# Sharing the transposed first-half output rows among Vector, Scalar and GpSimd engines during the second half's gate/up phase

A Trainium2 kernel in raw Bass, reviewed for correctness before it was run.

## The reference

~~~python
import numpy as np
import jax
import jax.numpy as jnp
def _softmax(x, axis=-1):
    return jax.nn.softmax(x, axis=axis)
def _gelu(x):
    return jax.nn.gelu(x, approximate=True)
def _silu(x):
    return jax.nn.silu(x)
def _sigmoid(x):
    return jax.nn.sigmoid(x)
def _layernorm(x, axis=-1, eps=1e-05):
    m = jnp.mean(x, axis=axis, keepdims=True)
    v = jnp.var(x, axis=axis, keepdims=True)
    return (x - m) / jnp.sqrt(v + eps)
def _scatter_add(tgt, idx, src, axis=0):
    return tgt.at[idx].add(src)
def _segment_sum(src, seg, n):
    return jax.ops.segment_sum(src, seg, n)
kernel_name = 'mk_prb_d1_jaxref_r4_3f738c'
def setup_inputs(seed: int=0):
    np.random.seed(seed)
    _w = jnp.asarray
    def _L0_attn_setup():
        import jax, jax.numpy as jnp
        import numpy as np
        HIDDEN = 1024
        N_HEADS = 32
        N_KV_HEADS = 8
        HEAD_DIM = HIDDEN // N_HEADS
        N_REP = N_HEADS // N_KV_HEADS
        KV_DIM = N_KV_HEADS * HEAD_DIM
        def _kaiming_uniform(key, out_f, in_f):
            bound = 1.0 / np.sqrt(in_f)
            return jax.random.uniform(key, (out_f, in_f), jnp.float32, -bound, bound)
        def bitnet_linear(x, weight, scale_param):
            s = jnp.maximum(jnp.mean(jnp.abs(weight), axis=1), 1e-08)
            binary_w = jnp.sign(weight / s[:, None])
            y = jnp.einsum('bsi,oi->bso', x, binary_w)
            y = y * (s * scale_param)[None, None, :]
            return jnp.nan_to_num(y, nan=0.0, posinf=1000000.0, neginf=-1000000.0)
        key = jax.random.key(seed)
        ks = jax.random.split(key, 5)
        return {'hidden_states': jax.random.normal(ks[0], (1, 512, HIDDEN), jnp.float32), 'q_weight': _kaiming_uniform(ks[1], HIDDEN, HIDDEN), 'q_scale': jnp.ones((HIDDEN,), jnp.float32), 'k_weight': _kaiming_uniform(ks[2], KV_DIM, HIDDEN), 'k_scale': jnp.ones((KV_DIM,), jnp.float32), 'v_weight': _kaiming_uniform(ks[3], KV_DIM, HIDDEN), 'v_scale': jnp.ones((KV_DIM,), jnp.float32), 'o_weight': _kaiming_uniform(ks[4], HIDDEN, HIDDEN), 'o_scale': jnp.ones((HIDDEN,), jnp.float32)}
    _L0_attn_in = _L0_attn_setup()
    def _L0_ffn_setup():
        import jax, jax.numpy as jnp
        import numpy as np
        GROUP_SIZE = 128
        def dequantize(imatrix, scales, zeros, group_size, out_dtype):
            rs = jnp.repeat(scales, group_size, axis=0)
            rz = jnp.repeat(zeros, group_size, axis=0)
            return ((imatrix.astype(rs.dtype) - rz.astype(rs.dtype)) * rs).astype(out_dtype)
        key = jax.random.key(seed)
        ks = jax.random.split(key, 10)
        H, I, G = (1024, 3584, GROUP_SIZE)
        B, S = (4, 512)
        x = jax.random.normal(ks[0], (B, S, H), dtype=jnp.float32)
        gate_w = jax.random.randint(ks[1], (H, I), 0, 16, dtype=jnp.int32)
        gate_z = jax.random.randint(ks[2], (H // G, I), 0, 16, dtype=jnp.int32)
        gate_s = jax.random.uniform(ks[3], (H // G, I), dtype=jnp.float32) * 0.01
        up_w = jax.random.randint(ks[4], (H, I), 0, 16, dtype=jnp.int32)
        up_z = jax.random.randint(ks[5], (H // G, I), 0, 16, dtype=jnp.int32)
        up_s = jax.random.uniform(ks[6], (H // G, I), dtype=jnp.float32) * 0.01
        down_w = jax.random.randint(ks[7], (I, H), 0, 16, dtype=jnp.int32)
        down_z = jax.random.randint(ks[8], (I // G, H), 0, 16, dtype=jnp.int32)
        down_s = jax.random.uniform(ks[9], (I // G, H), dtype=jnp.float32) * 0.01
        return {'x': x, 'gate_w': gate_w, 'gate_z': gate_z, 'gate_s': gate_s, 'up_w': up_w, 'up_z': up_z, 'up_s': up_s, 'down_w': down_w, 'down_z': down_z, 'down_s': down_s}
    _L0_ffn_in = _L0_ffn_setup()
    _d = {'L0_attn_hidden_states': _L0_attn_in['hidden_states'], 'L0_attn_q_weight': _L0_attn_in['q_weight'], 'L0_attn_q_scale': _L0_attn_in['q_scale'], 'L0_attn_k_weight': _L0_attn_in['k_weight'], 'L0_attn_k_scale': _L0_attn_in['k_scale'], 'L0_attn_v_weight': _L0_attn_in['v_weight'], 'L0_attn_v_scale': _L0_attn_in['v_scale'], 'L0_attn_o_weight': _L0_attn_in['o_weight'], 'L0_attn_o_scale': _L0_attn_in['o_scale'], 'L0_ffn_gate_w': _L0_ffn_in['gate_w'], 'L0_ffn_gate_z': _L0_ffn_in['gate_z'], 'L0_ffn_gate_s': _L0_ffn_in['gate_s'], 'L0_ffn_up_w': _L0_ffn_in['up_w'], 'L0_ffn_up_z': _L0_ffn_in['up_z'], 'L0_ffn_up_s': _L0_ffn_in['up_s'], 'L0_ffn_down_w': _L0_ffn_in['down_w'], 'L0_ffn_down_z': _L0_ffn_in['down_z'], 'L0_ffn_down_s': _L0_ffn_in['down_s']}
    _x0 = _d['L0_attn_hidden_states']
    _d['L0_attn_hidden_states'] = jax.random.normal(jax.random.fold_in(jax.random.key(seed), 1), (2, 1024, 1024), dtype=_x0.dtype)
    del _x0
    return _d
def reference(L0_attn_hidden_states, L0_attn_q_weight, L0_attn_q_scale, L0_attn_k_weight, L0_attn_k_scale, L0_attn_v_weight, L0_attn_v_scale, L0_attn_o_weight, L0_attn_o_scale, L0_ffn_gate_w, L0_ffn_gate_z, L0_ffn_gate_s, L0_ffn_up_w, L0_ffn_up_z, L0_ffn_up_s, L0_ffn_down_w, L0_ffn_down_z, L0_ffn_down_s):
    def _L0_attn_ref(hidden_states, q_weight, q_scale, k_weight, k_scale, v_weight, v_scale, o_weight, o_scale):
        import jax, jax.numpy as jnp
        import numpy as np
        HIDDEN = 1024
        N_HEADS = 32
        N_KV_HEADS = 8
        HEAD_DIM = HIDDEN // N_HEADS
        N_REP = N_HEADS // N_KV_HEADS
        KV_DIM = N_KV_HEADS * HEAD_DIM
        def _kaiming_uniform(key, out_f, in_f):
            bound = 1.0 / np.sqrt(in_f)
            return jax.random.uniform(key, (out_f, in_f), jnp.float32, -bound, bound)
        def bitnet_linear(x, weight, scale_param):
            s = jnp.maximum(jnp.mean(jnp.abs(weight), axis=1), 1e-08)
            binary_w = jnp.sign(weight / s[:, None])
            y = jnp.einsum('bsi,oi->bso', x, binary_w)
            y = y * (s * scale_param)[None, None, :]
            return jnp.nan_to_num(y, nan=0.0, posinf=1000000.0, neginf=-1000000.0)
        b, s, _ = hidden_states.shape
        q = bitnet_linear(hidden_states, q_weight, q_scale)
        k = bitnet_linear(hidden_states, k_weight, k_scale)
        v = bitnet_linear(hidden_states, v_weight, v_scale)
        q = q.reshape(b, s, N_HEADS, HEAD_DIM).transpose(0, 2, 1, 3)
        k = k.reshape(b, s, N_KV_HEADS, HEAD_DIM).transpose(0, 2, 1, 3)
        v = v.reshape(b, s, N_KV_HEADS, HEAD_DIM).transpose(0, 2, 1, 3)
        k = jnp.repeat(k, N_REP, axis=1)
        v = jnp.repeat(v, N_REP, axis=1)
        scores = jnp.einsum('bhqd,bhkd->bhqk', q, k) / np.sqrt(HEAD_DIM)
        attn = jax.nn.softmax(scores, axis=-1)
        out = jnp.einsum('bhqk,bhkd->bhqd', attn, v)
        out = out.transpose(0, 2, 1, 3).reshape(b, s, HIDDEN)
        return bitnet_linear(out, o_weight, o_scale)
    def _L0_ffn_ref(x, gate_w, gate_z, gate_s, up_w, up_z, up_s, down_w, down_z, down_s):
        import jax, jax.numpy as jnp
        import numpy as np
        GROUP_SIZE = 128
        def dequantize(imatrix, scales, zeros, group_size, out_dtype):
            rs = jnp.repeat(scales, group_size, axis=0)
            rz = jnp.repeat(zeros, group_size, axis=0)
            return ((imatrix.astype(rs.dtype) - rz.astype(rs.dtype)) * rs).astype(out_dtype)
        dt = x.dtype
        gate_proj = dequantize(gate_w, gate_s, gate_z, GROUP_SIZE, dt)
        up_proj = dequantize(up_w, up_s, up_z, GROUP_SIZE, dt)
        down_proj = dequantize(down_w, down_s, down_z, GROUP_SIZE, dt)
        gate = jax.nn.silu(jnp.dot(x, gate_proj))
        up = jnp.dot(x, up_proj)
        return jnp.dot(gate * up, down_proj)
    x = L0_attn_hidden_states
    xn = _layernorm(x, axis=-1)
    x = x + _L0_attn_ref(xn, L0_attn_q_weight, L0_attn_q_scale, L0_attn_k_weight, L0_attn_k_scale, L0_attn_v_weight, L0_attn_v_scale, L0_attn_o_weight, L0_attn_o_scale) + _L0_ffn_ref(xn, L0_ffn_gate_w, L0_ffn_gate_z, L0_ffn_gate_s, L0_ffn_up_w, L0_ffn_up_z, L0_ffn_up_s, L0_ffn_down_w, L0_ffn_down_z, L0_ffn_down_s)
    return x
_drawn_inputs = setup_inputs
def setup_inputs(seed=0):
    import zlib
    import numpy as np
    out = dict(_drawn_inputs(seed))
    spreads = {'L0_attn_q_scale': (1.0, 0.6),
     'L0_attn_k_scale': (1.0, 0.6),
     'L0_attn_v_scale': (1.0, 0.6),
     'L0_attn_o_scale': (1.0, 0.6)}
    factors = {'L0_attn_q_weight': 8.0,
     'L0_attn_k_weight': 8.0,
     'L0_attn_v_weight': 8.0,
     'L0_attn_o_weight': 8.0}
    for name, (base, spread) in spreads.items():
        noise = np.random.default_rng([zlib.crc32(name.encode()), seed]).standard_normal(out[name].shape)
        drawn = base * np.exp(spread * noise) if base else spread * noise
        out[name] = jnp.asarray(drawn.astype(out[name].dtype))
    for name, factor in factors.items():
        out[name] = (out[name] * factor).astype(out[name].dtype)
    return out
~~~

## The kernel before

This version passed the check below.

Parts that the change does not touch are left out, as marked.

~~~python
import concourse.bass as bass
from concourse import mybir
from contextlib import ExitStack
P = 128
T, H = 2048, 1024
S = 1024
KT = H // P
I = 3584
IT = I // P
PAIRS = IT // 2
D = 32
FQ, FK = 8, 2
NC = T // 512
NX = T // P
EPS = 1e-5
FMAX = 3.4028234663852886e38
XS = 256.0
QB = 4096.0
MU = 16384.0
UNITS, STEPS = 32, 512
LEAD = 25
TILES = 3 * IT
HALVES = 2
RING = 4
FLOOR = 2.0 ** -60
FIRST_WEIGHTS = 28
ADD_BEHIND = {4 + (9 * m + 1) // 2: FIRST_WEIGHTS + m for m in range(TILES - FIRST_WEIGHTS)}
RMAX = bass.bass_isa.ReduceOp.max
# ... lines 29 to 32 left out
EARLY_ROWS = [(2, p, h) for p in (10, 11) for h in range(2)] + [(3, p, h) for p in range(9) for h in range(2)] + [(3, p, 0) for p in range(9, 12)]
EARLY = len(EARLY_ROWS)
def early_row(c, p, h):
    return [EARLY_ROWS.index((c, p, h))] if (c, p, h) in EARLY_ROWS else []
def prob_slot(e):
    return (e + 2) % 8
def by_vector(u, hp):
    return u == UNITS - 1 and hp == 1
OUTPUTS = 2 * 2 * FQ
WO_GROUPS = ((0, 2), (2, 5), (5, 8))
def wo_group(k):
    return [a <= k < b for a, b in WO_GROUPS].index(True)
GU_VISITS = 8 * IT
DN_VISITS = 2 * 2 * IT
HALF_VISITS = GU_VISITS + DN_VISITS
TURNS = (1, 2)
# ... lines 49 to 52 left out
DN_BLOCKS = 2 * (IT // 4)
HALF_BLOCKS = IT + DN_BLOCKS
# ... lines 55 to 76 left out
def layer_kernel(nc, x, wq, sq, wk, sk, wv, sv, wo, so, gw, gz, gs, uw, uz, us, dw, dz, ds, out, zscr, wscr, yscr, kscr, vscr, rscr):
    f32, f16, i32 = mybir.dt.float32, mybir.dt.float16, mybir.dt.int32
    ALU = mybir.AluOpType
    ACT = mybir.ActivationFunctionType
    AX = mybir.AxisListType.X
    add, sub, mult, amin, amax, iseq = ALU.add, ALU.subtract, ALU.mult, ALU.min, ALU.max, ALU.is_equal
    ctx = ExitStack()
    with ctx:
        def sb(name, shape, dt=f32):
            return ctx.enter_context(nc.sbuf_tensor(name, shape, dt))
        def sem(name):
            return ctx.enter_context(nc.semaphore(name))
        xT = sb("xT", [P, 2, 2, KT, S], f16)
        zone = sb("zone", [P, 139 * 256])
        zone_a = zone[:, 0:64 * 256]
        zone_b = zone[:, 64 * 256:139 * 256]
        def view(zone, kb, words, dt=f32):
            v = zone[:, kb * 256:kb * 256 + words]
            return v if dt == f32 else v.bitcast(dt)
        x_all = view(zone_a, 0, 16384).rearrange("p (b n c) -> p b n c", b=2, n=16)
# ... lines 97 to 119 left out
        vst = view(zone_b, 68, 512).rearrange("p (n k d) -> p n k d", n=2, k=8)
        duo = [view(zone_b, kb, 1024) for kb in (64, 70, 8)]
        zone_d = zone_b[:, 74 * 256:75 * 256]
        mxs = zone_d[:, 0:64].rearrange("p (n h c) -> p n h c", n=2, h=2)
        mtop = zone_d[:, 64:80]
        ones = zone_d[:, 80:112]
        dcp = zone_d[:, 112:144].rearrange("p (n c) -> p n c", n=2)
        woT = view(zone_b, 20, 4096, f16).rearrange("p (k c) -> p k c", k=FQ)
        woraw = [view(zone_b, kb, 1024) for kb in (0, 12, 44, 48, 52, 12, 44, 8)]
        wosg = view(zone_b, 16, 1024, f16).rearrange("p (n c) -> p n c", n=2)
        yo2 = view(zone_b, 0, 1024).rearrange("p (n c) -> p n c", n=2)
        fino = view(zone_b, 4, 1024, i32).rearrange("p (n c) -> p n c", n=2)
        ro = view(zone_b, 36, 2048).rearrange("p (n c) -> p n c", n=4)
        snat = view(zone_b, 20, 1024)
        snat_g = snat[0:IT, :].rearrange("t (g c) -> t g c", g=KT)
        snat_u = snat[32:32 + IT, :].rearrange("t (g c) -> t g c", g=KT)
        snat_d = snat[64:64 + IT, :]
        hT = view(zone, 0, 28672, f16).rearrange("p (t h c) -> p t h c", t=IT, h=2)
        ring = view(zone, 112, 4096, f16).rearrange("p (n c) -> p n c", n=RING)
        sil = view(zone, 128, 2048).rearrange("p (n c) -> p n c", n=2)
        def x_half(hf):
            return xT[:, hf].rearrange("p h k t -> p (h k t)").bitcast(f32)
        znat = x_half(1)[0:IT, 0:3072].bitcast(i32)
        zf16 = x_half(1)[0:IT, 3072:4608].bitcast(f16)
        def sums(hf, oh):
            return x_half(hf)[:, 4096 * oh:4096 * oh + 4096].rearrange("p (o c) -> p o c", o=4)
        def rows(hf, n):
            if hf == 0:
                return view(zone, 96 + 8 * (n % 2), 2048).rearrange("p (b c) -> p b c", b=4)
            return x_half(0)[:, 2048 * n:2048 * n + 2048].rearrange("p (b c) -> p b c", b=4)
        id32 = sb("id32", [P, P])
        id16 = sb("id16", [P, P], f16)
        zone_c = sb("zone_c", [P, 768])
        bn = zone_c[:, 0:NX * 12].rearrange("p (n c) -> p n c", n=NX)
        mask = zone_c[:, 256:768]
        mrow = zone_c[0:16, 0:256].bitcast(f16).rearrange("p (n h c) -> p n h c", n=2, h=2)
        tab = zone_c[:, 0:IT * 16].rearrange("p (t m g) -> p t m g", t=IT, m=2)
        dtab = zone_c[:, IT * 16:IT * 24].rearrange("p (t o) -> p t o", t=IT)
        cmx = zone_c[:, IT * 24:IT * 26].rearrange("p (t m) -> p t m", t=IT)
        sm = sb("sm", [P, 274])
        def cols(a, n):
            return sm[:, a:a + n]
        ssum, spar, cc = cols(0, 20), cols(20, 20), cols(40, 20)
        mv = cols(60, 32).rearrange("p (n c) -> p n c", n=NX)
        ve, sd_, rs, t4 = cols(92, 4), cols(96, 4), cols(100, 4), cols(104, 4)
        fl, mark = cols(108, NX), cols(124, NX)
        cm, cmr, fac, gam = cols(140, 3), cols(143, 3), cols(146, 3), cols(149, 1)
        pmx, pmr, pmr2 = (cols(190 + 28 * j, 28) for j in range(3))
        inv = view(zone_b, 12, 448).rearrange("p (t m g) -> p t m g", t=IT, m=2)
        dinv = view(zone_b, 12, 224).rearrange("p (t o) -> p t o", t=IT)
        few = zone_b[:, 12 * 256 + 448:12 * 256 + 896].bitcast(i32)
        flo = zone_b[:, 12 * 256 + 896:12 * 256 + 960]
        own = zone_b[:, 12 * 256 + 960:12 * 256 + 1024]
        diag = zone_b[0:2 * IT, 16 * 256:16 * 256 + 2 * IT]
        cmt = sm[0:2 * IT, 60:61]
        ps = ctx.enter_context(nc.psum_tensor("ps", [P, 8, 512], f32))
        def bank16(b):
            return ps[:, b, :].bitcast(f16)
        def turn_bank(i):
            return 2 if i in (1, 3) else 6
        def output_bank(n):
            return n % 4 if n < 12 else n % 6 if n < 36 else 3 + n % 3 if n < 46 else 6 + n % 2
        def output_before(n):
            same = [m for m in range(n) if output_bank(m) == output_bank(n)]
            return same[-1] if same else None
        def attention_bank(n):
            return n % 2 if n < 16 else 6 + n % 2
        names = """x_first0 x_first1 x_first2 x_first3 x_in1 x_in2 x_in3 w_in0 w_in1 w_in2 w_in3 w_in4 w_in5 w_in6 w_in7 par_in snat_in znat_in z_out ident sgn_done abs_done wT_pe wT_out wTv_out
            stat_ok std_ok norm_ok xc_ok h_ok l_ok xh_pe xl_pe xh_out xl_out xlv_out snat_pe z_ok cmx_ok cmt_pe dg_ok pmr_pe pmr_ok
            cm_ok cmr_ok fac_ok chain
            qkv_pe y_ok mask_ok r_ok h2_ok lq_ok v_pe v_out
            kv_out q_in0 q_in1 q_in2 m_in0 m_in1 m_in2 k_in0 k_in1 v_in0 v_in1 const_ok
            s_pe max_ok top_ok m_pe mrow_ok sumv_ok tab_ok st_pe exp_ok pv_pe dn_pe sum_ok ev_ok evd_ok
            dc_in0 dc_in1 rc_ok rs_out rb_in0 rb_in1 mu_ok oh_ok ol_ok
            first0 first1 first2 first3 preset0 preset1 preset2 preset3 weights0 weights1 weights2 weights3 wgu_in0 wgu_in1 wd_in evb_ok
            wo_in0 wo_in1 wo_in2 wo_in3 wosgn_ok woabs_ok woT_pe woT_out co_ok o_pe yo_ok ro_ok acc_ok
            y_out0 y_out1 y_out2 y_out3 wr_in0 wr_in1 wr_in2 wr_in3
            first_pe second_pe act_ok dve_ok hi_ok lo_ok add_ok y_in0 y_in1 y_in2 y_in3 xr_in0 xr_in1 turn_pe turn_ok out_ok""".split()
        s = {n: sem(n) for n in names}
        WSRC = [(wq, i * P) for i in range(FQ)] + [(wk, i * P) for i in range(FK)] + [(wv, i * P) for i in range(FK)]
        NW = len(WSRC)
        QKV = [10, 11] + list(range(10))
        def channels(c, p):
            return QKV[p] if c < NC - 1 else ([10, 11, 8, 9] + list(range(8)))[p]
        def wait_sum(engine, u, j, hp):
            if by_vector(u, hp):
                engine.wait_ge(s["sumv_ok"], j + 1)
            elif u == UNITS - 1:
                engine.wait_ge(s["sum_ok"], duo_of(u, 0, 0) + j + 1)
            else:
                engine.wait_ge(s["sum_ok"], duo_of(u, j, hp) + 1)
        def by_dve(k):
            return k % 2 == 1 and k >= 7
        def wait_weights(engine, k):
            if by_dve(k):
                engine.wait_ge(s["wTv_out"], (k - 5) // 2)
            else:
                engine.wait_ge(s["wT_out"], k + 1 if k < 7 else k // 2 + 4)
        def wait_low_parts(engine, n):
            engine.wait_ge(s["xlv_out"], min(n, 2) if n < 4 else 3)
            if n >= 3:
                engine.wait_ge(s["xl_out"], 1 if n < 5 else n - 3)
        block = ctx.enter_context(nc.Block())
        @block.sync
        def _(sp):
            def load_x(c):
                for i in range(4 * c, 4 * c + 4):
                    b, r0 = i // 8, (i % 8) * P
# ... lines 228 to 343 left out
                if k == 14 and u + 3 < UNITS:
                    sp.wait_ge(s["st_pe"], 32 * u + 32)
                    load_q(u + 3)
                    if u % 2 == 1:
                        load_k(u // 2 + 2)
            def load_block(k):
                hf, j, buf = k // HALF_BLOCKS, k % HALF_BLOCKS, k % RING
                if j < IT:
                    src = wscr[j, 0:2, :, :].rearrange("m p c -> p m c")
                    dst = ring[:, buf, :].rearrange("p (m c) -> p m c", m=2)
                else:
                    oh, q = (j - IT) // (IT // 4), (j - IT) % (IT // 4)
                    src = wscr[4 * q:4 * q + 4, 2, :, 512 * oh:512 * oh + 512].rearrange("t p c -> p t c")
                    dst = ring[:, buf, :].rearrange("p (t c) -> p t c", t=4)
                if k >= RING:
                    sp.wait_ge(s["second_pe"], block_visit(k - RING) + 1)
                sp.dma_start(dst, src).then_inc(s[f"wr_in{buf}"], 16)
            def store_y(n):
                ot, b, s2 = n % 16 // 2, n // 16, n % 2
                sp.wait_ge(s["acc_ok"], n + 1)
                sp.dma_start(yscr[ot, :, b * S + s2 * 512:b * S + s2 * 512 + 512], ro[:, n % 4, :]).then_inc(s[f"y_out{n % 4}"], 16)
            def load_sums(hf, oh):
                src = yscr[4 * oh:4 * oh + 4, :, hf * S:(hf + 1) * S].rearrange("o p c -> p o c")
                sp.dma_start(sums(hf, oh), src).then_inc(s[f"y_in{2 * hf + oh}"], 16)
            def rows_of(of, hf, n):
                oh, th = n // 2, n % 2
                return of[hf, 512 * th:512 * th + 512, 512 * oh:512 * oh + 512].rearrange("(b p) c -> p b c", p=P)
            def load_rows(hf, n):
                sp.dma_start(rows(hf, n), rows_of(x, hf, n)).then_inc(s[f"xr_in{n % 2}"], 16)
            def store_rows(hf, n):
                sp.wait_ge(s["turn_ok"], 4 * (4 * hf + n) + 4)
                sp.dma_start(rows_of(out, hf, n), rows(hf, n)).then_inc(s["out_ok"], 16)
            def store_blocks(n):
                for b in range(4):
                    sp.wait_ge(s["turn_ok"], 4 * (4 + n) + b + 1)
                    sp.dma_start(rows_of(out, 1, n)[:, b, :], rows(1, n)[:, b, :]).then_inc(s["out_ok"], 16)
            sp.wait_ge(s["pv_pe"], round_of(UNITS - 1, 5) + 1)
            wait_sum(sp, UNITS - 1, 2, 1)
            load_wo(2)
            sp.wait_ge(s["pv_pe"], round_of(UNITS - 1, 6) + 1)
            wait_sum(sp, UNITS - 1, 3, 0)
            load_wo(3)
            wait_sum(sp, UNITS - 1, 3, 1)
            load_wo(4)
            sp.wait_ge(s["wosgn_ok"], 2)
            sp.wait_ge(s["woabs_ok"], 2)
            load_wo(5)
            for n in range(OUTPUTS):
                if n == 1:
                    compact_sums(UNITS - 1)
                elif n == 2:
                    store_inverse(UNITS - 1)
                elif n == 4:
                    spread_inverse(UNITS - 1)
                elif n == 3:
                    sp.wait_ge(s["wosgn_ok"], 3)
                    sp.wait_ge(s["woabs_ok"], 3)
                    load_wo(6)
                elif n == 5:
                    sp.wait_ge(s["dn_pe"], 4 * UNITS)
                    load_wo(7)
                elif n == 12:
                    for j in range(4):
                        sp.wait_ge(s[f"weights{j}"], 16 * (TILES // 4))
                    sp.wait_ge(s["wosgn_ok"], 5)
# ... lines 409 to 426 left out
            def turn_rows(j, n):
                sp.wait_ge(s["second_pe"], dn_visit(0, 1, IT - 1, 1) + 1)
                load_rows(0, n)
                load_rows(0, n + 1)
# ... lines 431 to 433 left out
                store_rows(0, n + 1)
                sp.wait_ge(s["out_ok"], 16 * (n + 2))
            turn_rows(TURNS[0], 0)
            turn_rows(TURNS[1], 2)
            for k in range(gu_block(1, 8), dn_block(1, 0, 0) + RING):
                load_block(k)
# ... lines 440 to 445 left out
            for n in range(4):
                store_blocks(n)
            sp.wait_ge(s["out_ok"], 16 * (4 + 16))
        @block.gpsimd
        def _(pool):
            nc.gpsimd.memset(id32[:], 0.0).then_inc(s["ident"], 1)
            nc.gpsimd.memset(id16[:], 0.0).then_inc(s["ident"], 1)
            pool.wait_ge(s["ident"], 2)
            for m in (id32, id16):
                nc.gpsimd.affine_select(out=m[:], in_=m[:], compare_op=ALU.not_equal, fill=1.0, base=0,
                                        pattern=[[-1, P]], channel_multiplier=1).then_inc(s["ident"], 1)
            pool.wait_ge(s["cm_ok"], 1)
            nc.gpsimd.partition_all_reduce(cmr, cm, P, RMAX).then_inc(s["cmr_ok"], 1)
            def add_weights(n):
                t, m = n // 3, n % 3
                if n < FIRST_WEIGHTS:
                    pool.wait_ge(s[f"first{n % 4}"], 16 * (n // 4 + 1))
                else:
                    pool.wait_ge(s[f"preset{n % 4}"], 16 * ((n - FIRST_WEIGHTS) // 4 + 1))
                if m < 2:
                    src = (gw, uw)[m].rearrange("(g p) i -> p g i", p=P)[:, :, t * P:(t + 1) * P]
                    dst = wscr[t, m, :, :].rearrange("p (g c) -> p g c", g=KT)
                else:
                    src, dst = dw[t * P:(t + 1) * P, :], wscr[t, m, :, :]
                nc.gpsimd.dma_start(dst, src, accum_op=add, max_dma_last_dim=4096).then_inc(s[f"weights{n % 4}"], 16)
            def preset_first(n):
                t, m = n // 3, n % 3
                nc.gpsimd.dma_start(wscr[t, m, :, :], zscr[t, m, :].partition_broadcast(P)).then_inc(s[f"first{n % 4}"], 16)
            pool.wait_ge(s["z_out"], 16)
            for n in range(4):
                preset_first(n)
            for n in range(FIRST_WEIGHTS):
                if n >= 4:
                    pool.wait_ge(s[f"weights{n % 4}"], 16 * (n // 4))
                add_weights(n)
                if n + 4 < FIRST_WEIGHTS:
                    preset_first(n + 4)
            pool.wait_ge(s["kv_out"], 32)
            nc.gpsimd.memset(kst[96:98, :, :], MU).then_inc(s["const_ok"], 1)
            pool.wait_ge(s["const_ok"], 1)
            nc.gpsimd.memset(ones, 1.0).then_inc(s["const_ok"], 1)
            def add_pair(u, j, hp):
                n, e = duo_of(u, j, hp), 16 * u + 4 * j + hp
                pool.wait_ge(s["exp_ok"], 2 * (e + 3))
                if n == 2:
                    pool.wait_ge(s["kv_out"], 64)
                if n >= 3:
                    pool.wait_ge(s["dn_pe"], (n - 3) // 2 + 1)
                nc.gpsimd.tensor_tensor(duo[n % 3], prob[:, prob_slot(e), :], prob[:, prob_slot(e + 2), :], add).then_inc(s["sum_ok"], 1)
            def divide(u):
                pool.wait_ge(s[f"rb_in{u % 2}"], 64 * (u // 2 + 1))
                nc.gpsimd.tensor_tensor(num[:, u % 2, :], num[:, u % 2, :], den[:, u % 2, :], mult).then_inc(s["mu_ok"], 1)
            def tail_of(u):
                pool.wait_ge(s["oh_ok"], u + 1)
                c0 = 512 * (u % 2)
                nc.gpsimd.tensor_tensor(qz[:, u // 2, 1, c0:c0 + 512], num[:, u % 2, :], qz[:, u // 2, 0, c0:c0 + 512], sub
                                        ).then_inc(s["ol_ok"], 1)
            for u in range(UNITS):
                for j in range(4):
                    for hp in range(2):
                        if not by_vector(u, hp):
                            add_pair(u, j, hp)
                        n = duo_of(u, j, hp)
                        if n in ADD_BEHIND:
                            add_weights(ADD_BEHIND[n])
                    if u >= 2 and j == 0:
                        divide(u - 2)
                    if u >= 2 and j == 2:
                        tail_of(u - 2)
            for u in range(UNITS - 2, UNITS):
                divide(u)
                tail_of(u)
            for j in range(4):
                pool.wait_ge(s[f"y_out{j}"], 16 * (OUTPUTS // 4))
            def split_hidden(hf, t):
                n = IT * hf + t
                pool.wait_ge(s["dve_ok"], gu_visit(hf, t, KT - 1) + 1)
                nc.gpsimd.tensor_copy(hT[:, t, 0, :], sil[:, t % 2, :]).then_inc(s["hi_ok"], 1)
                pool.wait_ge(s["hi_ok"], n + 1)
                nc.gpsimd.tensor_tensor(hT[:, t, 1, :], sil[:, t % 2, :], hT[:, t, 0, :], sub).then_inc(s["lo_ok"], 1)
            def add_attention(hf, oh, s2):
                pool.wait_ge(s["act_ok"], dn_visit(hf, oh, IT - 1, s2) + 1)
                pool.wait_ge(s[f"y_in{2 * hf + oh}"], 16)
                to = sums(hf, oh)[:, 2 * s2, :]
                nc.gpsimd.tensor_tensor(to, to, sil[:, s2, :], add).then_inc(s["add_ok"], 1)
            for hf in range(HALVES):
                for t in range(IT):
                    if hf == 1 and t == 24:
                        pool.wait_ge(s["out_ok"], 16 * 4)
                    split_hidden(hf, t)
                for oh in range(2):
                    for s2 in range(2):
                        add_attention(hf, oh, s2)
        @block.scalar
        def _(act):
            A = nc.scalar.activation
            def evac_high(i):
                act.wait_ge(s["xh_pe"], i + 1)
                if i == 8:
                    act.wait_ge(s["z_out"], 16)
                A(xT[:, i // 8, 0, :, (i % 8) * P:(i % 8 + 1) * P], bank16(turn_bank(i)).rearrange("p (k c) -> p k c", k=KT),
                  ACT.Copy).then_inc(s["xh_out"], 1)
            def evac_low(i):
                act.wait_ge(s["xl_pe"], i + 1)
                A(xT[:, i // 8, 1, :, (i % 8) * P:(i % 8 + 1) * P], bank16(turn_bank(i) + 1).rearrange("p (k c) -> p k c", k=KT),
                  ACT.Copy).then_inc(s["xl_out"], 1)
            def signs(k):
                act.wait_ge(s[f"w_in{k % 8}"], 16 * (k // 8 + 1))
                if k >= 2:
                    act.wait_ge(s["wT_pe"], k - 1)
                A(wsg[:, k % 2, :], wraw[:, k % 8, :], ACT.Sign).then_inc(s["sgn_done"], 1)
            def evac_weights(k):
                f = QKV[k]
                assert not by_dve(k)
                act.wait_ge(s["wT_pe"], k + 1)
                A(wT[:, :, f * P:(f + 1) * P], bank16(4 + k % 2).rearrange("p (k c) -> p k c", k=KT),
                  ACT.Copy).then_inc(s["wT_out"], 1)
            def deviation(c):
                act.wait_ge(s["stat_ok"], c + 1)
                A(sd_, ve, ACT.Sqrt).then_inc(s["std_ok"], 1)
            def high(i):
# ... lines 567 to 735 left out
                elif n == 1:
                    evacuate_sums(UNITS - 1)
                elif n == 8:
                    head_of(UNITS - 1)
            act.wait_ge(s["tab_ok"], 1)
            def act_gate(hf, t, g):
                v, s2 = gu_visit(hf, t, g), t % 2
                pair = ps[:, 4 * s2:4 * s2 + 2, :]
                act.wait_ge(s["first_pe"], v + 1)
                if g < KT - 1:
                    A(pair, pair, ACT.Copy, scale=tab[:, t, 0, g:g + 1]).then_inc(s["act_ok"], 1)
                else:
                    if IT * hf + t >= 2:
                        act.wait_ge(s["lo_ok"], IT * hf + t - 1)
                    if t < 2 and hf == 1:
                        act.wait_ge(s["add_ok"], 4)
                    A(sil[:, s2, :].rearrange("p (a c) -> p a c", a=2), pair, ACT.Silu,
                      scale=tab[:, t, 0, g:g + 1]).then_inc(s["act_ok"], 1)
            def act_down(hf, oh, it, s2):
                o = 4 * oh + 2 * s2
                pair = ps[:, 4 * s2:4 * s2 + 2, :]
                act.wait_ge(s["first_pe"], dn_visit(hf, oh, it, s2) + 1)
                if it < IT - 1:
                    A(pair, pair, ACT.Copy, scale=dtab[:, it, o:o + 1]).then_inc(s["act_ok"], 1)
                else:
                    act.wait_ge(s["lo_ok"], IT * (hf + 1))
                    if oh:
                        act.wait_ge(s["add_ok"], 4 * hf + s2 + 1)
                    A(sil[:, s2, :].rearrange("p (a c) -> p a c", a=2), pair, ACT.Copy,
                      scale=dtab[:, it, o:o + 1]).then_inc(s["act_ok"], 1)
            for hf in range(HALVES):
                for j in range(PAIRS):
                    for g in range(KT):
                        for s2 in range(2):
                            act_gate(hf, 2 * j + s2, g)
                for oh in range(2):
                    for it in range(IT):
                        for s2 in range(2):
                            act_down(hf, oh, it, s2)
        @block.vector
        def _(dve):
            V = nc.vector
            ch = Tally(s["chain"])
            def settle():
                dve.wait_ge(s["chain"], ch.value())
            def magnitude(k):
                f = QKV[k]
                dve.wait_ge(s[f"w_in{k % 8}"], 16 * (k // 8 + 1))
                V.tensor_reduce(ssum[:, f:f + 1], wraw[:, k % 8, :], AX, add,
                                apply_absolute_value=True).then_inc(s["abs_done"], 1)
            def moments(tiles):
                for i in tiles:
                    ch.inc(V.bn_stats(bn[:, i, 0:6], x_tile(i)[:, 0:2, :]))
                    ch.inc(V.bn_stats(bn[:, i, 6:12], x_tile(i)[:, 2:4, :]))
            def statistics(c):
                settle()
                for i in range(4 * c, 4 * c + 4):
                    ch.inc(V.bn_aggr(mv[:, i, :], bn[:, i, :]))
                settle()
                b4 = slice(4 * c, 4 * c + 4)
                V.tensor_scalar(ve, mv[:, b4, 1], EPS, None, add).then_inc(s["stat_ok"], 1)
                ch.inc(V.tensor_scalar(fl[:, b4], mv[:, b4, 1], 0.0, 0.0, mult, iseq))
                ch.inc(V.tensor_scalar(mark[:, b4], mv[:, b4, 0], 0.0, None, mult))
                settle()
                ch.inc(V.tensor_scalar(fl[:, b4], fl[:, b4], XS, None, mult))
            def inverse_deviation(c):
# ... lines 802 to 809 left out
                settle()
                ch.inc(V.tensor_scalar(t4, t4, -0.5, 1.5, mult, add))
                settle()
                ch.inc(V.tensor_tensor(rs, rs, t4, mult))
# ... lines 814 to 966 left out
            def add_pair(u, j, hp):
                n, e = duo_of(u, j, hp), 16 * u + 4 * j + hp
                dve.wait_ge(s["exp_ok"], 2 * (e + 3))
                dve.wait_ge(s["dn_pe"], (n - 3) // 2 + 1)
                V.tensor_tensor(duo[n % 3], prob[:, prob_slot(e), :], prob[:, prob_slot(e + 2), :], add).then_inc(s["sumv_ok"], 1)
            def limited(table, sizes, wide, mask):
                ch.inc(V.scalar_tensor_tensor(sizes, table, -1.0, table, mult, amax))
# ... lines 974 to 1045 left out
            def output_magnitude(i):
                dve.wait_ge(s[f"wo_in{i % 4}"], 16 * (i // 4 + 1))
                V.tensor_reduce(ssum[:, 12 + i:13 + i], woraw[i], AX, add,
                                apply_absolute_value=True).then_inc(s["woabs_ok"], 1)
            def output_scales(group):
# ... lines 1051 to 1114 left out
                    invert(UNITS - 1)
                elif n in (3, 5, 7):
                    output_magnitude(5 + (n - 3) // 2)
                    if n == 7:
                        output_scales(2)
                elif 13 <= n < 28 and n % 2 == 1:
                    quotients((n - 13) // 2)
            def dve_up(hf, t, g):
                v, s2 = gu_visit(hf, t, g), t % 2
                pair = ps[:, 4 * s2 + 2:4 * s2 + 4, :]
                dve.wait_ge(s["second_pe"], v + 1)
                if g < KT - 1:
                    V.tensor_scalar(pair, pair, tab[:, t, 1, g:g + 1], None, mult).then_inc(s["dve_ok"], 1)
                else:
                    dve.wait_ge(s["act_ok"], v + 1)
                    h = sil[:, s2, :].rearrange("p (a c) -> p a c", a=2)
                    V.scalar_tensor_tensor(h, pair, tab[:, t, 1, g:g + 1], h, mult, mult).then_inc(s["dve_ok"], 1)
            def dve_down(hf, oh, it, s2):
                o = 4 * oh + 2 * s2 + 1
                pair = ps[:, 4 * s2 + 2:4 * s2 + 4, :]
                dve.wait_ge(s["second_pe"], dn_visit(hf, oh, it, s2) + 1)
                if it < IT - 1:
                    V.tensor_scalar(pair, pair, dtab[:, it, o:o + 1], None, mult).then_inc(s["dve_ok"], 1)
                else:
                    dve.wait_ge(s[f"y_in{2 * hf + oh}"], 16)
                    to = sums(hf, oh)[:, 2 * s2 + 1, :].rearrange("p (a c) -> p a c", a=2)
                    V.scalar_tensor_tensor(to, pair, dtab[:, it, o:o + 1], to, mult, add).then_inc(s["dve_ok"], 1)
            def dve_turn(hf, n, s2):
                m, th = 4 * hf + n, n % 2
                dve.wait_ge(s[f"xr_in{n % 2}"], 16 * (n // 2 + 1) if hf == 0 else 16 * 4)
                for b in range(4):
                    i = 8 * hf + 4 * th + b
                    dve.wait_ge(s["turn_pe"], 4 * m + b + 1)
                    V.scalar_tensor_tensor(rows(hf, n)[:, b, :], ps[:, 4 * s2 + b, :], mark[:, i:i + 1], rows(hf, n)[:, b, :],
                                           add, add).then_inc(s["turn_ok"], 1)
            for hf in range(HALVES):
                for j in range(PAIRS):
                    if hf == 1 and j in TURNS:
                        for th in range(2):
                            dve_turn(0, 2 * TURNS.index(j) + th, th)
                    for g in range(KT):
                        for s2 in range(2):
                            dve_up(hf, 2 * j + s2, g)
                for oh in range(2):
                    for it in range(IT):
                        for s2 in range(2):
                            dve_down(hf, oh, it, s2)
            for n in range(4):
                dve_turn(1, n, n % 2)
        @block.tensor
        def _(pe):
            MM = nc.tensor.matmul
            TR = nc.tensor.transpose
            pe.wait_ge(s["ident"], 4)
            def turn_weights(k):
                pe.wait_ge(s["sgn_done"], k + 1)
                if k >= 2:
                    wait_weights(pe, k - 2)
                for t in range(KT):
                    last = TR(bank16(4 + k % 2)[:, t * P:(t + 1) * P], wsg[:, k % 2, t * P:(t + 1) * P], id16[:])
                last.then_inc(s["wT_pe"], 1)
# ... lines 1176 to 1400 left out
            def pe_gate_up(hf, t, g):
                v, s2, buf = gu_visit(hf, t, g), t % 2, gu_block(hf, t) % RING
                if g == 0:
                    pe.wait_ge(s[f"wr_in{buf}"], 16 * (gu_block(hf, t) // RING + 1))
                for m, freed, done in ((0, "act_ok", "first_pe"), (1, "dve_ok", "second_pe")):
                    if v >= 2:
                        pe.wait_ge(s[freed], v - 1)
                    elif (v, m) == (1, 1):
                        pe.wait_ge(s["yo_ok"], OUTPUTS)
                    for c in range(2):
                        for part in range(2):
                            last = MM(ps[:, 4 * s2 + 2 * m + c, :], ring[:, buf, m * H + g * P:m * H + (g + 1) * P],
                                      xT[:, hf, part, g, c * 512:(c + 1) * 512],
                                      start=(g == 0 and part == 0), stop=(part == 1), skip_group_check=(g > 0))
                    last.then_inc(s[done], 1)
            def pe_down(hf, oh, it, s2):
                v, k = dn_visit(hf, oh, it, s2), dn_block(hf, oh, it // 4)
                if s2 == 0:
                    if it % 4 == 0:
                        pe.wait_ge(s[f"wr_in{k % RING}"], 16 * (k // RING + 1))
                    pe.wait_ge(s["lo_ok"], IT * hf + it + 1)
                for m, freed, done in ((0, "act_ok", "first_pe"), (1, "dve_ok", "second_pe")):
                    pe.wait_ge(s[freed], v - 1)
                    o = 2 * s2 + m
                    for c in range(2):
                        for part in range(2):
                            last = MM(ps[:, 4 * s2 + 2 * m + c, :],
                                      ring[:, k % RING, (it % 4) * 512 + o * P:(it % 4) * 512 + (o + 1) * P],
                                      hT[:, it, part, c * 512:(c + 1) * 512],
                                      start=(it == 0 and part == 0), stop=(part == 1), skip_group_check=(it > 0))
                    last.then_inc(s[done], 1)
            def pe_turn(hf, n, s2, visits):
                oh, th = n // 2, n % 2
                pe.wait_ge(s["act_ok"], visits)
                pe.wait_ge(s["dve_ok"], visits)
                pe.wait_ge(s["add_ok"], 4 * hf + 2 * oh + 2)
                if hf == 1 and n >= 2:
                    pe.wait_ge(s["turn_ok"], 4 * (4 + n - 1))
                for b in range(4):
                    c0 = (4 * th + b) * P
                    for o in range(4):
                        last = TR(ps[:, 4 * s2 + b, o * P:(o + 1) * P], sums(hf, oh)[:, o, c0:c0 + P], id32[:])
                    last.then_inc(s["turn_pe"], 1)
            for hf in range(HALVES):
                for j in range(PAIRS):
                    if hf == 1 and j in TURNS:
                        n = 2 * TURNS.index(j)
                        for th in range(2):
                            pe_turn(0, n + th, th, gu_visit(1, 2 * j + th, 0) - 1)
                    for g in range(KT):
                        for s2 in range(2):
                            if hf == 1 and j in TURNS and g == 0:
                                pe.wait_ge(s["turn_ok"], 4 * (2 * TURNS.index(j) + s2 + 1))
                            pe_gate_up(hf, 2 * j + s2, g)
                for oh in range(2):
                    for it in range(IT):
                        for s2 in range(2):
                            pe_down(hf, oh, it, s2)
            for n in range(4):
                pe_turn(1, n, n % 2, HALVES * HALF_VISITS - (n == 0))
_INS = ['L0_attn_hidden_states', 'L0_attn_q_weight', 'L0_attn_q_scale', 'L0_attn_k_weight', 'L0_attn_k_scale',
        'L0_attn_v_weight', 'L0_attn_v_scale', 'L0_attn_o_weight', 'L0_attn_o_scale',
        'L0_ffn_gate_w', 'L0_ffn_gate_z', 'L0_ffn_gate_s', 'L0_ffn_up_w', 'L0_ffn_up_z', 'L0_ffn_up_s',
        'L0_ffn_down_w', 'L0_ffn_down_z', 'L0_ffn_down_s']
def kernel(**inputs):
    import numpy as _np
    import concourse.bacc as _bacc
    from concourse import mybir as _mybir
    from concourse.bass_utils import run_bass_kernel_spmd as _run
    nc = _bacc.Bacc("TRN2", target_bir_lowering=False, num_devices=1)
    arrays, args = {}, []
    for name in _INS:
        a = _np.ascontiguousarray(inputs[name])
        arrays[f"in_{name}_dram"] = a
        args.append(nc.dram_tensor(f"in_{name}_dram", a.shape, _mybir.dt.from_np(a.dtype), kind="ExternalInput").ap())
    args.append(nc.dram_tensor("out_0_dram", (2, 1024, 1024), _mybir.dt.float32, kind="ExternalOutput").ap())
    args.append(nc.dram_tensor("zero_points", (28, 3, 1024), _mybir.dt.float16, kind="Internal").ap())
    args.append(nc.dram_tensor("dequantised", (28, 3, 128, 1024), _mybir.dt.float16, kind="Internal").ap())
    args_kv = [nc.dram_tensor("keys", (4, 2, 128, 1024), _mybir.dt.float16, kind="Internal").ap(),
               nc.dram_tensor("values", (16, 128, 256), _mybir.dt.float32, kind="Internal").ap(),
               nc.dram_tensor("inverse_sums", (32, 2048), _mybir.dt.float32, kind="Internal").ap()]
    args.append(nc.dram_tensor("attention", (8, 128, 2048), _mybir.dt.float32, kind="Internal").ap())
    layer_kernel(nc, *args, *args_kv)
# ... lines 1484 to 1486 left out
~~~

## The change

While the second half's gate/up matmuls begin, the first half's summed output is transposed back into rows, and x is added before the rows are stored. The change takes half of this work off the Vector engine. Vector still finishes banks 0 and 2 of each group, while Scalar copies banks 1 and 3 out of PSUM with the mark as bias into a staging buffer `turned`, and GpSimd adds that buffer into the x rows. Two new semaphores, `half_ok` and `mix_ok`, carry the hand-over, and the `turn_ok` thresholds are renumbered for two increments per first-half group.

~~~diff
--- before.py
+++ after.py
@@ -146,8 +146,10 @@
         def rows(hf, n):
             if hf == 0:
                 return view(zone, 96 + 8 * (n % 2), 2048).rearrange("p (b c) -> p b c", b=4)
             return x_half(0)[:, 2048 * n:2048 * n + 2048].rearrange("p (b c) -> p b c", b=4)
+        def turned(n):
+            return view(zone, 88 + 4 * (n % 2), 1024).rearrange("p (b c) -> p b c", b=2)
         id32 = sb("id32", [P, P])
         id16 = sb("id16", [P, P], f16)
         zone_c = sb("zone_c", [P, 768])
         bn = zone_c[:, 0:NX * 12].rearrange("p (n c) -> p n c", n=NX)
@@ -193,9 +195,9 @@
             dc_in0 dc_in1 rc_ok rs_out rb_in0 rb_in1 mu_ok oh_ok ol_ok
             first0 first1 first2 first3 preset0 preset1 preset2 preset3 weights0 weights1 weights2 weights3 wgu_in0 wgu_in1 wd_in evb_ok
             wo_in0 wo_in1 wo_in2 wo_in3 wosgn_ok woabs_ok woT_pe woT_out co_ok o_pe yo_ok ro_ok acc_ok
             y_out0 y_out1 y_out2 y_out3 wr_in0 wr_in1 wr_in2 wr_in3
-            first_pe second_pe act_ok dve_ok hi_ok lo_ok add_ok y_in0 y_in1 y_in2 y_in3 xr_in0 xr_in1 turn_pe turn_ok out_ok""".split()
+            first_pe second_pe act_ok dve_ok hi_ok lo_ok add_ok half_ok mix_ok y_in0 y_in1 y_in2 y_in3 xr_in0 xr_in1 turn_pe turn_ok out_ok""".split()
         s = {n: sem(n) for n in names}
         WSRC = [(wq, i * P) for i in range(FQ)] + [(wk, i * P) for i in range(FK)] + [(wv, i * P) for i in range(FK)]
         NW = len(WSRC)
         QKV = [10, 11] + list(range(10))
@@ -370,13 +372,14 @@
                 return of[hf, 512 * th:512 * th + 512, 512 * oh:512 * oh + 512].rearrange("(b p) c -> p b c", p=P)
             def load_rows(hf, n):
                 sp.dma_start(rows(hf, n), rows_of(x, hf, n)).then_inc(s[f"xr_in{n % 2}"], 16)
             def store_rows(hf, n):
-                sp.wait_ge(s["turn_ok"], 4 * (4 * hf + n) + 4)
+                sp.wait_ge(s["turn_ok"], 2 * n + 2)
+                sp.wait_ge(s["mix_ok"], 2 * n + 2)
                 sp.dma_start(rows_of(out, hf, n), rows(hf, n)).then_inc(s["out_ok"], 16)
             def store_blocks(n):
                 for b in range(4):
-                    sp.wait_ge(s["turn_ok"], 4 * (4 + n) + b + 1)
+                    sp.wait_ge(s["turn_ok"], 8 + 4 * n + b + 1)
                     sp.dma_start(rows_of(out, 1, n)[:, b, :], rows(1, n)[:, b, :]).then_inc(s["out_ok"], 16)
             sp.wait_ge(s["pv_pe"], round_of(UNITS - 1, 5) + 1)
             wait_sum(sp, UNITS - 1, 2, 1)
             load_wo(2)
@@ -527,13 +530,22 @@
                 pool.wait_ge(s["act_ok"], dn_visit(hf, oh, IT - 1, s2) + 1)
                 pool.wait_ge(s[f"y_in{2 * hf + oh}"], 16)
                 to = sums(hf, oh)[:, 2 * s2, :]
                 nc.gpsimd.tensor_tensor(to, to, sil[:, s2, :], add).then_inc(s["add_ok"], 1)
+            def mix_rows(n):
+                pool.wait_ge(s[f"xr_in{n % 2}"], 16 * (n // 2 + 1))
+                for b in (1, 3):
+                    pool.wait_ge(s["half_ok"], 2 * n + (b + 1) // 2)
+                    nc.gpsimd.tensor_tensor(rows(0, n)[:, b, :], rows(0, n)[:, b, :], turned(n)[:, b // 2, :], add).then_inc(s["mix_ok"], 1)
             for hf in range(HALVES):
                 for t in range(IT):
                     if hf == 1 and t == 24:
                         pool.wait_ge(s["out_ok"], 16 * 4)
                     split_hidden(hf, t)
+                    if hf == 1 and t % 2 == 1 and (t + 1) // 2 in TURNS:
+                        n = 2 * TURNS.index((t + 1) // 2)
+                        mix_rows(n)
+                        mix_rows(n + 1)
                 for oh in range(2):
                     for s2 in range(2):
                         add_attention(hf, oh, s2)
         @block.scalar
@@ -762,10 +774,19 @@
                     if oh:
                         act.wait_ge(s["add_ok"], 4 * hf + s2 + 1)
                     A(sil[:, s2, :].rearrange("p (a c) -> p a c", a=2), pair, ACT.Copy,
                       scale=dtab[:, it, o:o + 1]).then_inc(s["act_ok"], 1)
+            def act_turn(n, s2):
+                th = n % 2
+                for b in (1, 3):
+                    i = 4 * th + b
+                    act.wait_ge(s["turn_pe"], 4 * n + b + 1)
+                    A(turned(n)[:, b // 2, :], ps[:, 4 * s2 + b, :], ACT.Identity, bias=mark[:, i:i + 1]).then_inc(s["half_ok"], 1)
             for hf in range(HALVES):
                 for j in range(PAIRS):
+                    if hf == 1 and j in TURNS:
+                        for th in range(2):
+                            act_turn(2 * TURNS.index(j) + th, th)
                     for g in range(KT):
                         for s2 in range(2):
                             act_gate(hf, 2 * j + s2, g)
                 for oh in range(2):
@@ -1141,9 +1162,9 @@
                     V.scalar_tensor_tensor(to, pair, dtab[:, it, o:o + 1], to, mult, add).then_inc(s["dve_ok"], 1)
             def dve_turn(hf, n, s2):
                 m, th = 4 * hf + n, n % 2
                 dve.wait_ge(s[f"xr_in{n % 2}"], 16 * (n // 2 + 1) if hf == 0 else 16 * 4)
-                for b in range(4):
+                for b in range(4) if hf else (0, 2):
                     i = 8 * hf + 4 * th + b
                     dve.wait_ge(s["turn_pe"], 4 * m + b + 1)
                     V.scalar_tensor_tensor(rows(hf, n)[:, b, :], ps[:, 4 * s2 + b, :], mark[:, i:i + 1], rows(hf, n)[:, b, :],
                                            add, add).then_inc(s["turn_ok"], 1)
@@ -1434,9 +1455,9 @@
                 pe.wait_ge(s["act_ok"], visits)
                 pe.wait_ge(s["dve_ok"], visits)
                 pe.wait_ge(s["add_ok"], 4 * hf + 2 * oh + 2)
                 if hf == 1 and n >= 2:
-                    pe.wait_ge(s["turn_ok"], 4 * (4 + n - 1))
+                    pe.wait_ge(s["turn_ok"], 8 + 4 * (n - 1))
                 for b in range(4):
                     c0 = (4 * th + b) * P
                     for o in range(4):
                         last = TR(ps[:, 4 * s2 + b, o * P:(o + 1) * P], sums(hf, oh)[:, o, c0:c0 + P], id32[:])
@@ -1449,9 +1470,10 @@
                             pe_turn(0, n + th, th, gu_visit(1, 2 * j + th, 0) - 1)
                     for g in range(KT):
                         for s2 in range(2):
                             if hf == 1 and j in TURNS and g == 0:
-                                pe.wait_ge(s["turn_ok"], 4 * (2 * TURNS.index(j) + s2 + 1))
+                                pe.wait_ge(s["turn_ok"], 2 * (2 * TURNS.index(j) + s2 + 1))
+                                pe.wait_ge(s["half_ok"], 2 * (2 * TURNS.index(j) + s2 + 1))
                             pe_gate_up(hf, 2 * j + s2, g)
                 for oh in range(2):
                     for it in range(IT):
                         for s2 in range(2):
~~~

## The check

The check is the build for the chip, then a run in the instruction-level simulator with its race detector on. The run must end, and the outputs must be finite and agree with the reference within bounds. The ways it can end:

A. it passes
B. a data race: two accesses to the same memory (SBUF, PSUM or DRAM) that nothing orders, a PSUM bank conflict among them
C. a semaphore race: a wait that different increments can meet, or an increment or clear that is not ordered with a wait and can change what the wait sees
D. deadlock or hang: instructions wait on each other for ever, whether the build finds the cycle, the simulator stops, or the run times out
E. NaN or inf turns up in an output or on the way
F. wrong values: finite, but they differ from the reference by more than the check allows
G. a read of memory that was never written or still holds another tile's data, or an access out of bounds
H. the build refuses the kernel: no space, an operand or instruction that the hardware rules do not allow, or a check of the builder such as low-precision accumulation
I. the chip stops the program with an error

## The review, before the run

**Semaphore counts.**
- `turn_ok` now gets 2 increments for each of 4 first-half groups (8 in all), then 4 per second-half group. `2 * n + 2`, `8 + 4 * n + b + 1` and `8 + 4 * (n - 1)` all match.
- `half_ok` and `mix_ok` each have one producer and rise by 2 per group. Pool's waits of `2 * n + (b + 1) // 2` give 1,2 / 3,4 / 5,6 / 7,8. Safe.
- Pool's `xr_in` waits of 16 and 32 cannot be met by a wrong load. SP reloads a row buffer only after `out_ok`, which follows `mix_ok`.

**PSUM.** For each group, PE fills banks 4*s2+0..3 and signals after each bank. Vector reads banks 0 and 2; Scalar reads 1 and 3. Before refilling, PE waits for both `turn_ok` and `half_ok` at `2 * (2 * TURNS.index(j) + s2 + 1)`, which is 2, 4, 6, 8. Safe.

**`rows(0, n)`.** Vector and Pool write disjoint b slices after the load. The store waits for both counts, and the next load waits for `out_ok`. Pool's wait for `out_ok` 64 at t == 24 still guards hT[24..27]. Safe.

**`turned` against hT.** It occupies 88..96 KB, which is hT[22] and hT[23].
- First-half PE reads of those tiles precede the `turn_pe` increments that Scalar waits for, so the first overwrite is ordered.
- Pool writes hT[22] in the second half after its own `mix_rows`, with its own `hi_ok` waits of the `split_hidden` calls in between, and it has waited on `half_ok`. Safe.

**`turned` against itself.** `turned(n)` picks its slot by `n % 2`, so groups 2 and 3 (j = 2) overwrite the slots of groups 0 and 1 (j = 1). The readers are Pool's `mix_rows(0)` and `mix_rows(1)`. The writer is `act_turn(2, 0)` and `act_turn(3, 1)`, whose only own wait is `act.wait_ge(s["turn_pe"], 4 * n + b + 1)`. That leaves the indirect routes from Pool's read to Scalar's next write:
- **Through `lo_ok`:** Scalar's last such wait before j = 2 is in `act_gate(1, 3, 7)`, for 28 + 3 - 1 = 30. Pool reaches 30 at the end of `split_hidden(1, 1)`, and `mix_rows(0)` and `mix_rows(1)` come after that call. The count 31, which would cover them, is first awaited in `act_gate(1, 4, 7)`, after `act_turn`.
- **Through PE:** `pe_turn(0, 2, ...)` and `pe_turn(0, 3, ...)` wait on `act_ok`, `dve_ok` and `add_ok` 4. The `dve_ok` target ends with j = 1's `dve_up`, before `dve_turn(0, 2)`. `half_ok` reports Scalar's write and says nothing of Pool's read.
- **Through `mix_ok`:** only SP waits on it. It reaches `xr_in` for n = 2, 3, which Vector and Pool await, but Scalar does not. Vector's wait sits in `dve_turn(0, 2)`, on which Scalar's `turn_pe` does not depend.
- **Through weight blocks:** some SP lines of `turn_rows` are hidden. The following loop starts at block t = 8, so they apparently load t = 4..7. PE uses these only after `pe_turn`.

So no chain orders Pool's read of `turned(0)` before Scalar's write of `turned(2)`, and likewise for slot 1. In time the gap is wide: j = 1 holds 16 visits of 8 matmuls with N = 512, and Pool needs only four short adds. Values would probably survive. A detector that follows semaphore order would still report write-after-read. A Scalar wait on `mix_ok` or `xr_in`, or four slots instead of two, would close it.

**Deadlock.** `act_turn(0)` needs only PE, and PE needs only j = 0's evacuations. Pool then proceeds, SP stores and reloads, and groups 2 and 3 follow. No cycle found.

**Numerics and legality.** (ps + mark) + x is the same fp32 sum as before. `mark[:, 4*th+b]` is the right column for the first half. Scalar reads PSUM and writes SBUF, and Pool touches only SBUF. The semaphore list is near 145 of the 256 on the core, of which some are reserved.

Least trusted: the reuse of `turned(n)` between n and n + 2.

Chances: A 12%, B 80%, C 2%, D 2%, E 1%, F 1%, G 1%, H 1%, I 0%.

Forecast: B

## The result

The version failed with a data race.

~~~text
RaceCondition: Single-core race (core 0)
WRITE(zone) without proper synchronization with prior op READ(zone) which is Pool instruction #507, but this WRITE is only synchronized with Pool instructions through #506.
Prior Instruction I-2783 :  PL TensorTensor wait:S[half_ok]>=1 out=[dt.float32@zone_set+25088:[[35584, 128], [1, 512]]] in=[dt.float32@zone_set+25088:[[35584, 128], [1, 512]], dt.float32@zone_set+22528:[[35584, 128], [1, 512]]] op=AluOpType.add  update:S[mix_ok]++1
Current Instruction I-7723 : ACT Activation wait:S[turn_pe]>=10 out=[dt.float32@zone_set+22528:[[35584, 128], [1, 512]]] in=[dt.float32@ps_set+512:[[4096, 128], [1, 512]], dt.float32@sm_set+125:[[274, 128], [1, 1]], 1, 0] func=ActivationFunctionType.Identity  update:S[half_ok]++1
~~~

## The repair

A later version passed the same check. Against the failing version:

~~~diff
--- before.py
+++ after.py
@@ -774,18 +774,20 @@
                     if oh:
                         act.wait_ge(s["add_ok"], 4 * hf + s2 + 1)
                     A(sil[:, s2, :].rearrange("p (a c) -> p a c", a=2), pair, ACT.Copy,
                       scale=dtab[:, it, o:o + 1]).then_inc(s["act_ok"], 1)
             def act_turn(n, s2):
                 th = n % 2
                 for b in (1, 3):
                     i = 4 * th + b
                     act.wait_ge(s["turn_pe"], 4 * n + b + 1)
+                    if n >= 2:
+                        act.wait_ge(s["mix_ok"], 2 * (n - 2) + (b + 1) // 2)
                     A(turned(n)[:, b // 2, :], ps[:, 4 * s2 + b, :], ACT.Identity, bias=mark[:, i:i + 1]).then_inc(s["half_ok"], 1)
             for hf in range(HALVES):
                 for j in range(PAIRS):
                     if hf == 1 and j in TURNS:
                         for th in range(2):
                             act_turn(2 * TURNS.index(j) + th, th)
                     for g in range(KT):
                         for s2 in range(2):
                             act_gate(hf, 2 * j + s2, g)
~~~

## Why

**The fault.** `turned` has two slots, `view(zone, 88 + 4 * (n % 2), 1024)`, for four first-half groups. Group 2 therefore writes where group 0's staged banks lay, and group 3 writes where group 1's lay. Scalar fills a slot in `act_turn` and Pool empties it in `mix_rows`. The forward hand-over exists: Pool waits on `half_ok` before it reads. The return hand-over is missing. Scalar's only wait in `act_turn` is `act.wait_ge(s["turn_pe"], 4 * n + b + 1)`, which reports that PE has filled the PSUM bank and says nothing about Pool.

**The message, decoded.**
- The write goes to `zone` + 22528, and 22528 = 88 * 256, which is slot 0, block `b // 2` = 0.
- Its wait is `turn_pe` >= 10. With 4 * n + b + 1 = 10 and b = 1, n is 2. PSUM offset 512 is bank 1, and `sm` offset 125 is `mark` column 1, which agrees. This is `act_turn(2, 0)`, b = 1.
- The prior read waits for `half_ok` >= 1, which is 2 * 0 + 1, so it is `mix_rows(0)`, b = 1. Its output at 25088 = 96 * 256 + 512 is `rows(0, 0)`, block 1.

**Why Scalar is ordered only up to the Pool instruction before that read.** Scalar's newest wait on Pool before `act_turn(2, 0)` is in `act_gate(1, 3, 7)`: `lo_ok` >= 28 + 3 - 1 = 30. The count 30 is raised by the last instruction of `split_hidden(1, 1)`. In Pool's code `mix_rows(0)` comes directly after that call. This agrees with "only synchronized with Pool instructions through #506" and a read at #507. The message does not say what #506 is, so naming it as that subtraction is an inference from code order.

No indirect route helps. `pe_turn(0, 2, ...)` waits on `act_ok`, `dve_ok` and `add_ok`, and none of these follows `mix_rows` at the needed point. Only SP waits on `mix_ok`. Its effect reaches Vector and Pool through the next `xr_in`, but it does not reach Scalar before Scalar's writes for groups 2 and 3.

**The repair.** It adds two lines in `act_turn`: `if n >= 2:` and `act.wait_ge(s["mix_ok"], 2 * (n - 2) + (b + 1) // 2)`. For n = 2 the thresholds are 1 and 2; for n = 3 they are 3 and 4. Pool raises `mix_ok` in exactly the order (group 0, b = 1), (group 0, b = 3), (group 1, b = 1), (group 1, b = 3). Each Scalar write therefore waits for the very read that used the same half-slot two groups earlier.

Groups 0 and 1 need no such wait, because they are the first users of the slots as staging buffers, and PE's first-half reads of hT[22] and hT[23] there come before the `turn_pe` increments that Scalar awaits. The repair cures the fault, since it adds the missing reader-to-writer edge. It closes no cycle either: Pool's reads for groups 0 and 1 wait for Scalar's earlier writes and the earlier row loads, and they stand behind `split_hidden(1, 1)`, which waits for j = 0's visits. The repaired version passed, and the diff contains nothing else.

**Not settled.** The message names one pair. The same hole for b = 3 and for group 3 follows from the code but was not reported. Whether the values would have been wrong in the failing version is not shown.

## On a chip

The missing order is real on a chip too: "Trainium Architecture — The Big Picture" says that engines have separate instruction streams and synchronise only through semaphores, so a late Pool would add group 2's rows into group 0's output. By the code the margin is wide, because j = 1's gate/up matmuls lie between Pool's release and Scalar's overwrite, so harm looks unlikely; no chip run is shown.

## The review in hindsight

The forecast was right, and so was the mechanism. The deciding step was to list the users of `turned(n)` by `n % 2` and then ask what carries Pool's read back to Scalar. The count of 30 for `lo_ok` in `act_gate(1, 3, 7)`, set against `mix_rows` coming after `split_hidden(1, 1)`, agrees with the boundary that the tool's message reports. The remark that `half_ok` "reports Scalar's write and says nothing of Pool's read" names the missing direction, and a Scalar wait on `mix_ok` is the repair that passed.

One suggestion was left loose: "four slots instead of two" gave no address. Extending upward from 88 KB in steps of 4 would put two slots at 96 and 100 KB, on top of `rows(0, n)`, which starts at `96 + 8 * (n % 2)`. The extra slots would need another place, for example 80 and 84 KB, where the same check against `hT` applies (not run).

## What to carry to other kernels

When work moves to another engine through a staging buffer, check two orders: reader after writer, and the next writer after the last reader. Set the number of slots against the number of groups, and for each reuse name the wait on the writing engine that covers the old read. A wait that proves the reading engine reached the instruction just before the read is one instruction short, and a long gap in time does not replace a semaphore, in the race detector's eyes or on a chip.
